# A change to a kernel

A Trainium2 kernel in Tile. Each change is traced through the code before it is run; then its result is given, and at the end why.

## The reference

~~~python
import numpy as np
import jax
import jax.numpy as jnp
def _softmax(x, axis=-1):
    return jax.nn.softmax(x, axis=axis)
def _gelu(x):
    return jax.nn.gelu(x, approximate=True)
def _silu(x):
    return jax.nn.silu(x)
def _sigmoid(x):
    return jax.nn.sigmoid(x)
def _layernorm(x, axis=-1, eps=1e-05):
    m = jnp.mean(x, axis=axis, keepdims=True)
    v = jnp.var(x, axis=axis, keepdims=True)
    return (x - m) / jnp.sqrt(v + eps)
def _scatter_add(tgt, idx, src, axis=0):
    return tgt.at[idx].add(src)
def _segment_sum(src, seg, n):
    return jax.ops.segment_sum(src, seg, n)
kernel_name = 'mk_recurrent_d1_jaxref_r4_cfdb0b'
def setup_inputs(seed: int=0):
    np.random.seed(seed)
    _w = jnp.asarray
    def _L0_attn_setup():
        import jax, jax.numpy as jnp
        import numpy as np
        B, T, D, H = (4, 512, 256, 16)
        HD = D // H
        def l2_norm(x, eps=1e-12):
            return x / jnp.maximum(jnp.linalg.norm(x, axis=-1, keepdims=True), eps)
        key = jax.random.key(seed)
        ks = jax.random.split(key, 11)
        std = 0.02
        w = lambda k, shape: jax.random.normal(k, shape, jnp.float32) * std
        return dict(x=jax.random.normal(ks[0], (B, T, D), jnp.float32), Wq=w(ks[1], (D, D)), Wk=w(ks[2], (D, D)), Wv=w(ks[3], (D, D)), Wgamma=w(ks[4], (D, H)), Wf1=w(ks[5], (D, HD)), Wf2=w(ks[6], (HD, D)), Wog1=w(ks[7], (D, HD)), Wog2=w(ks[8], (HD, D)), norm_w=jnp.ones((D,), jnp.float32), Wo=w(ks[9], (D, D)))
    _L0_attn_in = _L0_attn_setup()
    def _L0_ffn_setup():
        import jax, jax.numpy as jnp
        import numpy as np
        B, S, D = (2, 512, 256)
        E, K, DFF = (8, 2, 4 * 256)
        EPS_GATE = 1e-08
        EPS_LN = 1e-05
        key = jax.random.key(seed)
        ks = jax.random.split(key, 4)
        scaled = lambda k, shape, fan: jax.random.normal(k, shape, jnp.float32) / np.sqrt(fan).astype(np.float32)
        return {'x': jax.random.normal(ks[0], (B, S, D), jnp.float32), 'Wg': scaled(ks[1], (D, E), D), 'bg': jnp.zeros((E,), jnp.float32), 'W1': scaled(ks[2], (E, D, DFF), D), 'b1': jnp.zeros((E, DFF), jnp.float32), 'W2': scaled(ks[3], (E, DFF, D), DFF), 'b2': jnp.zeros((E, D), jnp.float32), 'gamma': jnp.ones((D,), jnp.float32), 'beta': jnp.zeros((D,), jnp.float32)}
    _L0_ffn_in = _L0_ffn_setup()
    _d = {'L0_attn_x': _L0_attn_in['x'], 'L0_attn_Wq': _L0_attn_in['Wq'], 'L0_attn_Wk': _L0_attn_in['Wk'], 'L0_attn_Wv': _L0_attn_in['Wv'], 'L0_attn_Wgamma': _L0_attn_in['Wgamma'], 'L0_attn_Wf1': _L0_attn_in['Wf1'], 'L0_attn_Wf2': _L0_attn_in['Wf2'], 'L0_attn_Wog1': _L0_attn_in['Wog1'], 'L0_attn_Wog2': _L0_attn_in['Wog2'], 'L0_attn_norm_w': _L0_attn_in['norm_w'], 'L0_attn_Wo': _L0_attn_in['Wo'], 'L0_ffn_Wg': _L0_ffn_in['Wg'], 'L0_ffn_bg': _L0_ffn_in['bg'], 'L0_ffn_W1': _L0_ffn_in['W1'], 'L0_ffn_b1': _L0_ffn_in['b1'], 'L0_ffn_W2': _L0_ffn_in['W2'], 'L0_ffn_b2': _L0_ffn_in['b2'], 'L0_ffn_gamma': _L0_ffn_in['gamma'], 'L0_ffn_beta': _L0_ffn_in['beta']}
    _x0 = _d['L0_attn_x']
    _d['L0_attn_x'] = jax.random.normal(jax.random.fold_in(jax.random.key(seed), 1), (8, 512, 256), dtype=_x0.dtype)
    del _x0
    return _d
def reference(L0_attn_x, L0_attn_Wq, L0_attn_Wk, L0_attn_Wv, L0_attn_Wgamma, L0_attn_Wf1, L0_attn_Wf2, L0_attn_Wog1, L0_attn_Wog2, L0_attn_norm_w, L0_attn_Wo, L0_ffn_Wg, L0_ffn_bg, L0_ffn_W1, L0_ffn_b1, L0_ffn_W2, L0_ffn_b2, L0_ffn_gamma, L0_ffn_beta):
    def _L0_attn_ref(x, Wq, Wk, Wv, Wgamma, Wf1, Wf2, Wog1, Wog2, norm_w, Wo):
        import jax, jax.numpy as jnp
        import numpy as np
        B, T, D, H = (4, 512, 256, 16)
        HD = D // H
        def l2_norm(x, eps=1e-12):
            return x / jnp.maximum(jnp.linalg.norm(x, axis=-1, keepdims=True), eps)
        b, n, d = x.shape
        q = jax.nn.silu(x @ Wq)
        k = jax.nn.silu(x @ Wk)
        v = x @ Wv
        log_f = jax.nn.log_sigmoid(x @ Wf1 @ Wf2)
        gamma = -jax.nn.sigmoid(x @ Wgamma)
        q = q.reshape(b, n, H, HD)
        k = l2_norm(k.reshape(b, n, H, HD))
        v = v.reshape(b, n, H, HD)
        gk = log_f.reshape(b, n, H, HD)
        a = k * gamma[..., None] * jnp.exp(gk)
        def step(S, inp):
            qt, kt, vt, at, gkt = inp
            S = S * jnp.exp(gkt)[..., None]
            sab = jnp.einsum('bhk,bhkv->bhv', at, S)
            S = S + kt[..., None] * (sab[..., None, :] + vt[..., None, :])
            ot = jnp.einsum('bhk,bhkv->bhv', qt, S)
            return (S, ot)
        seq = tuple((jnp.moveaxis(t, 1, 0) for t in (q, k, v, a, gk)))
        S0 = jnp.zeros((b, H, HD, HD), x.dtype)
        _, o = jax.lax.scan(step, S0, seq)
        o = jnp.moveaxis(o, 0, 1).reshape(b, n, d)
        o = o * jax.nn.sigmoid(x @ Wog1 @ Wog2)
        mu = o.mean(-1, keepdims=True)
        var = ((o - mu) ** 2).mean(-1, keepdims=True)
        o = (o - mu) * jax.lax.rsqrt(var + 1e-05) * norm_w
        return o @ Wo
    def _L0_ffn_ref(x, Wg, bg, W1, b1, W2, b2, gamma, beta):
        import jax, jax.numpy as jnp
        import numpy as np
        B, S, D = (2, 512, 256)
        E, K, DFF = (8, 2, 4 * 256)
        EPS_GATE = 1e-08
        EPS_LN = 1e-05
        b, s, d = x.shape
        xf = x.reshape(-1, d)
        T = xf.shape[0]
        num_experts = Wg.shape[1]
        logits = xf @ Wg + bg
        w = jax.nn.softmax(logits, axis=-1)
        top_w, top_idx = jax.lax.top_k(w, K)
        top_w = top_w / (top_w.sum(axis=-1, keepdims=True) + EPS_GATE)
        cw = jnp.zeros((T, num_experts), xf.dtype).at[jnp.arange(T)[:, None], top_idx].add(top_w)
        out = jnp.zeros_like(xf)
        for e in range(num_experts):
            h = jax.nn.gelu(xf @ W1[e] + b1[e], approximate=False)
            y = h @ W2[e] + b2[e]
            out = out + cw[:, e:e + 1] * y
        mu = out.mean(axis=-1, keepdims=True)
        var = out.var(axis=-1, keepdims=True)
        out = (out - mu) / jnp.sqrt(var + EPS_LN) * gamma + beta
        return out.reshape(b, s, d)
    x = L0_attn_x
    xn = _layernorm(x, axis=-1)
    s = _L0_attn_ref(xn, L0_attn_Wq, L0_attn_Wk, L0_attn_Wv, L0_attn_Wgamma, L0_attn_Wf1, L0_attn_Wf2, L0_attn_Wog1, L0_attn_Wog2, L0_attn_norm_w, L0_attn_Wo)
    g = _silu(_L0_ffn_ref(xn, L0_ffn_Wg, L0_ffn_bg, L0_ffn_W1, L0_ffn_b1, L0_ffn_W2, L0_ffn_b2, L0_ffn_gamma, L0_ffn_beta))
    x = x + s * g
    return x
_drawn_inputs = setup_inputs
def setup_inputs(seed=0):
    import zlib
    import numpy as np
    out = dict(_drawn_inputs(seed))
    spreads = {'L0_attn_norm_w': (1.0, 0.2),
     'L0_ffn_bg': (0.0, 0.1),
     'L0_ffn_b1': (0.0, 0.365),
     'L0_ffn_b2': (0.0, 0.1),
     'L0_ffn_gamma': (1.0, 0.2),
     'L0_ffn_beta': (0.0, 0.404)}
    factors = {'L0_attn_Wgamma': 8.0,
     'L0_attn_Wf1': 8.0,
     'L0_attn_Wf2': 8.0,
     'L0_attn_Wog1': 8.0,
     'L0_attn_Wog2': 8.0}
    for name, (base, spread) in spreads.items():
        noise = np.random.default_rng([zlib.crc32(name.encode()), seed]).standard_normal(out[name].shape)
        drawn = base * np.exp(spread * noise) if base else spread * noise
        out[name] = jnp.asarray(drawn.astype(out[name].dtype))
    for name, factor in factors.items():
        out[name] = (out[name] * factor).astype(out[name].dtype)
    return out
~~~

## The kernel

This version passes the check below. Parts that the changes do not touch are left out, as marked.

~~~python
from contextlib import ExitStack
import concourse.bass as bass
import concourse.tile as tile
from concourse import mybir
from concourse.masks import make_identity
from concourse._compat import with_exitstack
F32 = mybir.dt.float32
I32 = mybir.dt.int32
AF = mybir.ActivationFunctionType
ALU = mybir.AluOpType
AX = mybir.AxisListType
PSUM = bass.MemoryType.PSUM
DRAM = bass.MemoryType.DRAM
P = 128
NB = 64
CS = [16, 16, 16, 16, 16, 16, 16, 16]
HB = 4
TS = 256
# ... lines 19 to 42 left out
):
    nc = tc.nc
    B, T, D = x.shape
    H = Wgamma.shape[1]
    HD = D // H
    E, _, DFF = W1.shape
    KD = D // P
    NF = DFF // P
    NTB = T // NB
    NP = B * NB // P
    NT = NTB * NP
    HP = P // HD
    SB = HB * HD
    NSB = P // SB
    NX = 2 * NT * P // TS + E - 1
    assert B * H == P and KD == 2 and 2 * NB == P and B * NB == 512 and NP == 4
    assert len(CS) == NTB and NSB <= 4 and 2 * SB <= P
    const = ctx.enter_context(tc.tile_pool(name="const", bufs=1))
    dram = ctx.enter_context(tc.tile_pool(name="dram", bufs=1, space=DRAM))
    ps_c = ctx.enter_context(tc.tile_pool(name="ps_c", bufs=1, space=PSUM))
    ps_p = ctx.enter_context(tc.tile_pool(name="ps_p", bufs=4, space=PSUM))
# ... lines 64 to 77 left out
    nc.vector.tensor_reduce(
        heads,
        ident.rearrange("p (s h k) -> p h s k", h=HB, k=HD),
        AX.XY,
        ALU.add,
    )
    xs_dram = dram.tile([NX * TS, D], F32, name="xs_dram")
    y_dram = dram.tile([NX * TS, D], F32, name="y_dram")
    kqd_d, g_d, og_d, v_d, fq_d, pc_d, kt_d, ro_d, o_d = ([] for _ in range(9))
    for s, C in enumerate(CS):
        for to, shape, name in (
            (kqd_d, [3, P, HD, NB], "kqd"),
            (g_d, [P, NB], "g"),
            (og_d, [HD, B * NB], "og"),
            (v_d, [B // 2, NB, 2, D], "v"),
            (fq_d, [P, HD, 2 * NB], "fq"),
            (pc_d, [P, HD, NB // C], "pc"),
            (kt_d, [NB, P, HD], "kt"),
            (ro_d, [B // 2, NB // C, 2 * C, 2 * D], "ro"),
            (o_d, [P, NB, HD], "o"),
        ):
            to.append(dram.tile(shape, F32, name=f"{name}_{s}"))
    cw = const.tile([P, NT, E], F32, name="cw")
    share = const.tile([P, 2, NT], F32, name="share")
    slot = const.tile([P, 2, NT], I32, name="slot")
    owner = const.tile([P, NX], I32, name="owner")
    bias = const.tile([P, NX, NF], F32, name="bias")
    wo_sb = const.tile([P, KD, D], F32, name="wo_sb")
    wog2_sb = const.tile([HD, D], F32, name="wog2_sb")
    b2_sb = const.tile([E, D], F32, name="b2_sb")
# ... lines 108 to 114 stand in the diff
        return ap.rearrange("(c bb) t d -> bb t c d", bb=2)[bb, s * NB : (s + 1) * NB]
    prologue = ctx.enter_context(ExitStack())
    tokens = prologue.enter_context(tc.tile_pool(name="tokens", bufs=1, side="right"))
    xn = tokens.tile([P, NT, D], F32, name="xn")
    b1T = tokens.tile([P, E * NF], F32, name="b1T")
    projecting = ExitStack()
    setup = projecting.enter_context(tc.tile_pool(name="setup", bufs=2, side="right"))
    def load_weight(name, w, n):
# ... lines 123 to 132 stand in the diff
            nc.vector.bn_stats(st, xt[:, n])
            nc.vector.bn_aggr(mv[:, n], st)
        rstd = setup.tile([P, NP], F32, name="rstd")
        nc.scalar.activation(rstd, mv[:, :, 1], AF.Sqrt, bias=eps)
        nc.vector.reciprocal(rstd, rstd)
        for n in range(NP):
            nc.vector.tensor_scalar(
# ... lines 140 to 148 stand in the diff
        )
    wf2_sb = setup.tile([HD, D], F32, name="wf2_sb", bufs=1)
# ... lines 151 to 161 stand in the diff
            for n in range(NP):
                nc.tensor.transpose(
# ... lines 164 to 169 stand in the diff
                    pg[:, (s * NP + n) * E : (s * NP + n + 1) * E],
                    xT[:, j, n * P : (n + 1) * P],
                    wg_sb[:, j],
# ... lines 173 to 178 stand in the diff
                nc.tensor.matmul(
                    pp[: hi - lo], w[:, j, lo:hi], xT[:, j], start=(j == 0), stop=(j == KD - 1)
                )
            return pp
        def stage():
            return setup.tile([P, B * NB], F32, tag="stage", name="st_p", bufs=4)
        def spread(dst, piece, src):
            rows = dst.rearrange("(b h) k t -> h k b t", h=H)[piece * HP : (piece + 1) * HP]
            nc.sync.dma_start(
                rows.rearrange("h k b t -> (h k) b t"), src.rearrange("p (b t) -> p b t", b=B)
            )
        pfg = project_by(wfg_sb, 0, 64 + HD)
        f1 = setup.tile([HD, B * NB], F32, name="f1", bufs=1)
        nc.scalar.copy(f1, pfg[:HD])
        gs = setup.tile([64 + HD, B * NB], F32, name="gs", bufs=1)
        nc.scalar.activation(gs[32 : 32 + H], pfg[32 : 32 + H], AF.Sigmoid)
        nc.scalar.copy(gs[64:], pfg[64 : 64 + HD])
# ... lines 196 to 200 left out
        for i in range(KD):
# ... lines 202 to 206 left out
        for n, w in ((0, wk_sb), (1, wq_sb)):
            for i in range(KD):
# ... lines 209 to 212 left out
        for n in range(0, NP, 2):
            pv = bank("pv")
            for k in range(2):
                for j in range(KD):
                    nc.tensor.matmul(
                        pv[:, k * D : (k + 1) * D],
                        xT[:, j, (n + k) * P : (n + k + 1) * P],
                        wv_sb[:, j],
                        start=(j == 0),
                        stop=(j == KD - 1),
                    )
# ... lines 224 to 257 stand in the diff
        step = 1
        while step < NT:
            t = gp.tile(shape, F32, tag="sums", name="sums", bufs=2)
            nc.vector.tensor_copy(t[:, :step], sums[-1][:, :step])
            nc.vector.tensor_tensor(
                t[:, step:], sums[-1][:, step:], sums[-1][:, : NT - step], ALU.add
            )
            sums.append(t)
            step *= 2
        upto = sums[-1]
        before = gp.tile(shape, F32, name="before")
        nc.vector.tensor_tensor(before, upto, both, ALU.subtract)
        pr = ps_p.tile([P, 512], F32, tag="ps", name="pr")
        flat = "p n e -> p (n e)"
        nc.tensor.matmul(pr[:, : NT * E], ones, before.rearrange(flat), start=True, stop=False)
        nc.tensor.matmul(pr[:, : NT * E], upper, both.rearrange(flat), start=False, stop=True)
        pn = ps_p.tile([P, 512], F32, tag="ps", name="pn")
        nc.tensor.matmul(pn[:, :E], ones, upto[:, NT - 1], start=True, stop=True)
        full = gp.tile([P, E], F32, name="full")
        whole = gp.tile([P, E], I32, name="whole")
        nc.vector.tensor_scalar_add(full, pn[:, :E], float(TS - 1))
# ... lines 279 to 284 left out
        end = full
        step = 1
        while step < E:
            t = gp.tile([P, E], F32, tag="end", name="end", bufs=2)
            nc.vector.tensor_copy(t[:, :step], end[:, :step])
            nc.vector.tensor_tensor(t[:, step:], end[:, step:], end[:, : E - step], ALU.add)
            end = t
            step *= 2
        base = gp.tile([P, E], F32, name="base")
        nc.vector.tensor_tensor(base, end, full, ALU.subtract)
        row = gp.tile(shape, F32, name="row")
        nc.vector.tensor_tensor(
# ... lines 297 to 299 left out
            ALU.add,
        )
        rowf = gp.tile([P, 2, NT], F32, name="rowf")
        for i, hot in enumerate((hot1, hot2)):
            at = gp.tile(shape, F32, tag="sums", name="at", bufs=2)
            nc.vector.tensor_tensor(at, hot, row, ALU.mult)
            nc.vector.tensor_reduce(rowf[:, i], at, AX.X, ALU.add)
        nc.vector.tensor_copy(slot, rowf)
        first = gp.tile([P, NX], I32, name="first")
        nc.gpsimd.iota(first, [[TS, NX]], base=0, channel_multiplier=0)
        firstf = gp.tile([P, NX], F32, name="firstf")
        nc.vector.tensor_copy(firstf, first)
        tiles = [P, NX, E]
        past = gp.tile(tiles, F32, name="past")
        nc.vector.tensor_tensor(
            past,
            firstf.unsqueeze(2).to_broadcast(tiles),
            end.unsqueeze(1).to_broadcast(tiles),
            ALU.is_ge,
        )
        which = gp.tile([P, NX], F32, name="which")
        nc.vector.tensor_reduce(which, past, AX.X, ALU.add)
        nc.vector.tensor_scalar_min(which, which, float(E - 1))
        nc.vector.tensor_copy(owner, which)
        number = gp.tile([P, E], I32, name="number")
        nc.gpsimd.iota(number, [[1, E]], base=0, channel_multiplier=0)
        numberf = gp.tile([P, E], F32, name="numberf")
        nc.vector.tensor_copy(numberf, number)
        nc.vector.tensor_tensor(
            past,
            which.unsqueeze(2).to_broadcast(tiles),
            numberf.unsqueeze(1).to_broadcast(tiles),
            ALU.is_equal,
        )
        pick = [P, NX, NF, E]
        picked = gp.tile(pick, F32, name="picked")
        nc.vector.tensor_tensor(
            picked,
            past.unsqueeze(2).to_broadcast(pick),
            b1T.rearrange("p (e f) -> p f e", e=E).unsqueeze(1).to_broadcast(pick),
# ... lines 340 to 347 stand in the diff
            rank = gp.tile([P, E], F32, name="rank")
            for e in range(E):
                nc.gpsimd.memset(rank[:, e : e + 1], float(E - e))
            lg = gp.tile(shape, F32, name="lg")
            nc.vector.tensor_tensor(
                lg,
                pg[:, : NT * E].rearrange("p (n e) -> p n e", e=E),
                bg_sb.unsqueeze(1).to_broadcast(shape),
                ALU.add,
            )
            m = gp.tile([P, NT], F32, name="m")
            nc.vector.tensor_reduce(m, lg, AX.X, ALU.max)
            nc.vector.tensor_tensor(lg, lg, wide(m), ALU.subtract)
            w = gp.tile(shape, F32, name="w")
            nc.scalar.activation(w, lg, AF.Exp)
            tot = gp.tile([P, NT], F32, name="tot")
            nc.vector.tensor_reduce(tot, w, AX.X, ALU.add)
            nc.vector.reciprocal(tot, tot)
            nc.vector.tensor_tensor(w, w, wide(tot), ALU.mult)
            def first_of_largest(v, name):
                top = gp.tile([P, NT], F32, name=f"top{name}")
                nc.vector.tensor_reduce(top, v, AX.X, ALU.max)
                hot = gp.tile(shape, F32, name=f"hot{name}")
                nc.vector.tensor_tensor(hot, v, wide(top), ALU.is_equal)
                nc.vector.tensor_tensor(
                    hot, hot, rank.unsqueeze(1).to_broadcast(shape), ALU.mult
                )
                first = gp.tile([P, NT], F32, name=f"first{name}")
                nc.vector.tensor_reduce(first, hot, AX.X, ALU.max)
                nc.vector.tensor_tensor(hot, hot, wide(first), ALU.is_equal)
                return top, hot
            top1, hot1 = first_of_largest(w, "1")
            rest = gp.tile(shape, F32, name="rest")
            nc.vector.scalar_tensor_tensor(rest, hot1, -2.0, w, ALU.mult, ALU.add)
            top2, hot2 = first_of_largest(rest, "2")
            nc.vector.tensor_tensor(cw, hot1, hot2, ALU.add)
            route(gp, wide, hot1, hot2, cw)
            den = gp.tile([P, NT], F32, name="den")
            nc.vector.tensor_tensor(den, top1, top2, ALU.add)
            nc.vector.tensor_scalar_add(den, den, 1e-8)
            nc.vector.reciprocal(den, den)
            nc.vector.tensor_tensor(share[:, 0], top1, den, ALU.mult)
            nc.vector.tensor_tensor(share[:, 1], top2, den, ALU.mult)
            nc.vector.tensor_tensor(cw, cw, w, ALU.mult)
            nc.vector.tensor_tensor(cw, cw, wide(den), ALU.mult)
    def scatter():
        for n in range(NT):
            for i in range(2):
                ins = nc.gpsimd.indirect_dma_start(
                    out=xs_dram[:, :],
                    out_offset=bass.IndirectOffsetOnAxis(ap=slot[:, i, n : n + 1], axis=0),
                    in_=xn[:, n],
                    in_offset=None,
                )
                tc.declare_no_dep(
                    ins.ins, group="scatter", reason="no two tokens have the same row"
                )
                tc.add_to_no_dep_group("scatter", ins.ins)
    def fine(s):
# ... lines 407 to 420 stand in the diff
            for m in shape:
                size *= m
            axes = "abcd"[: len(shape)]
# ... lines 424 to 467 stand in the diff
            fq_d[s].rearrange("(g h) k x -> (h k) g x", h=HP),
# ... lines 469 to 477 stand in the diff
                    Z[:, :, :i, C:],
                    Z[:, :, :i, C:],
                    step[:, 2, i].unsqueeze(2).to_broadcast([P, n, i, HD]),
                    ALU.mult,
                )
                pr = scratch([n, i, HD])
                nc.vector.tensor_tensor(
                    pr,
                    Z[:, :, :i, C:],
                    step[:, 0, i].unsqueeze(2).to_broadcast([P, n, i, HD]),
                    ALU.mult,
                )
                nc.vector.tensor_reduce(A[:, :, i, :i], pr, AX.X, ALU.add)
            pr = scratch([n, i + 1, HD])
            nc.vector.tensor_tensor(
                pr,
                Z[:, :, : i + 1, C:],
                step[:, 1, i].unsqueeze(2).to_broadcast([P, n, i + 1, HD]),
# ... lines 496 to 502 stand in the diff
            nc.vector.tensor_tensor(
                pr,
                Z[:, :, l, l:].unsqueeze(2).to_broadcast([P, n, l, w]),
                A[:, :, l, :l].unsqueeze(3).to_broadcast([P, n, l, w]),
# ... lines 507 to 540 stand in the diff
                        VZ[lo : lo + C],
                        v_d[s][q, at].rearrange("(c i) b d -> i c (b d)", i=C),
                    )
                    nc.sync.dma_start(
                        KT[lo : lo + C],
# ... lines 546 to 555 stand in the diff
                            S[lo : lo + SB, q, m],
                            start=True,
# ... lines 558 to 564 stand in the diff
                ro.rearrange(shape, m=4, v=SB),
                p1.rearrange("p b m v -> p m b v"),
                VZ[:, c % GC].rearrange(shape, m=4, v=SB),
# ... lines 568 to 579 stand in the diff
                                p4[b * SB : (b + 1) * SB, q, m],
                                KT[32 * q : 32 * q + C, c % GC, lo : lo + SB],
                                ro[32 * q : 32 * q + C, lo : lo + SB],
# ... lines 583 to 590 stand in the diff
                        S.rearrange(flat)[:, :, at],
                        p4.rearrange(flat)[:, :, at],
                        heads[:, h : h + 1],
                        dec.rearrange(flat)[:, :, at],
                        ALU.mult,
                        ALU.add,
                    )
                state[0] = S
            if c % 2 == 1:
                for q in range(4):
                    nc.sync.dma_start(
                        ro_d[s][q, c - 1 : c + 1].rearrange("c r d -> r c d"),
                        RO[32 * q : 32 * q + 2 * C],
                    )
            yield
# ... lines 606 to 612 stand in the diff
                ro_d[s][q].rearrange("c r (p v) -> p (c r) v", v=HD),
            )
# ... lines 615 to 621 stand in the diff
                Z[:, :, j, j:C].unsqueeze(3).to_broadcast(shape),
                ro[:, :, j].unsqueeze(2).to_broadcast(shape),
                ALU.mult,
            )
            o = ro[:, :, C + j :]
            nc.vector.tensor_tensor(o, o, pr, ALU.add)
            yield
        nc.sync.dma_start(
# ... lines 630 to 638 stand in the diff
        for s in range(NTB):
            FA, PcF, Z = made
            n = NB // CS[s]
            beside, total = [], 0
            if last is not None:
                beside.append(output(s - 1, last))
                total += output_steps(s - 1)
            if s + 1 < NTB:
                beside.append(fine(s + 1))
# ... lines 648 to 654 stand in the diff
                        done += 1
                    except StopIteration as e:
                        made = e.value
# ... lines 658 to 664 stand in the diff
        nc.sync.dma_start(
            w1, W1[bass.ds(e, 1)].rearrange("o (j p) f -> p (o j) f", p=P)
        )
        w2 = mp.tile([P, NF, D], F32, name="w2")
        nc.sync.dma_start(
            w2, W2[bass.ds(e, 1)].rearrange("o (f p) d -> p (o f) d", p=P)
        )
        xs = mp.tile([P, TS // P, D], F32, name="xs")
        nc.sync.dma_start(
            xs, xs_dram[t * TS : (t + 1) * TS].rearrange("(n p) d -> p n d", p=P)
        )
        return w1, w2, xs
    def ffn_tile(mp, t, w1, w2, xs):
        pt = bank("pt").rearrange("p (j t) -> p j t", j=KD)
        for j in range(KD):
# ... lines 680 to 683 left out
        xT = mp.tile([P, KD, TS], F32, name="xT_s")
        nc.scalar.copy(xT, pt)
        yield
        h = mp.tile([P, NF, TS], F32, name="h")
        for f in range(0, NF, 2):
            ph = bank("ph").rearrange("p (k t) -> p k t", k=2)
            for k in range(2):
                for j in range(KD):
                    nc.tensor.matmul(
                        ph[:, k],
                        w1[:, j, (f + k) * P : (f + k + 1) * P],
                        xT[:, j],
                        start=(j == 0),
                        stop=(j == KD - 1),
# ... lines 698 to 701 left out
            yield
        py = bank("py").rearrange("p (n d) -> p n d", d=D)
        for n in range(TS // P):
            for f in range(NF):
                nc.tensor.matmul(
# ... lines 707 to 710 left out
                    stop=(f == NF - 1),
                )
            yield
        y = mp.tile([P, TS // P, D], F32, name="y", bufs=1)
        nc.scalar.copy(y, py)
        nc.sync.dma_start(
            y_dram[t * TS : (t + 1) * TS].rearrange("(n p) d -> p n d", p=P), y
        )
        yield
    def combine(fp, s):
        g = fp.tile([P, NP, D], F32, tag=f"gate{s}", name="gate", bufs=1)
        mv = fp.tile([P, NP, 2], F32, name="mv_g")
        for i in range(NP):
# ... lines 724 to 730 stand in the diff
            ys = []
            for k in range(2):
                y = fp.tile([P, D], F32, name=f"y{k}", bufs=2)
                nc.gpsimd.indirect_dma_start(
                    out=y,
                    out_offset=None,
# ... lines 737 to 739 left out
                ys.append(y)
            nc.vector.scalar_tensor_tensor(
                g[:, i], ys[0], share[:, 0, n : n + 1], pb2[:, :D], ALU.mult, ALU.add
            )
            nc.vector.scalar_tensor_tensor(
                g[:, i], ys[1], share[:, 1, n : n + 1], g[:, i], ALU.mult, ALU.add
            )
            st = fp.tile([P, 6], F32, name="st_g", bufs=4)
            nc.vector.bn_stats(st, g[:, i])
            nc.vector.bn_aggr(mv[:, i], st)
        rstd = fp.tile([P, NP], F32, name="rstd_g")
        nc.scalar.activation(rstd, mv[:, :, 1], AF.Sqrt, bias=eps)
        nc.vector.reciprocal(rstd, rstd)
        for i in range(NP):
            nc.vector.tensor_scalar(
                g[:, i], g[:, i], mv[:, i, 0:1], rstd[:, i : i + 1], ALU.subtract, ALU.mult
            )
        wide = [P, NP, D]
        nc.vector.tensor_tensor(g, g, gam_sb.unsqueeze(1).to_broadcast(wide), ALU.mult)
        nc.vector.tensor_tensor(g, g, bet_sb.unsqueeze(1).to_broadcast(wide), ALU.add)
        nc.scalar.activation(g, g, AF.Silu)
        return g
    def finish(fp, s, g):
        xt = fp.tile([P, NP, D], F32, name="xt_f")
        for bb in range(2):
            nc.sync.dma_start(xt[bb * NB : (bb + 1) * NB], rows_of(x, s, bb))
        og1 = fp.tile([HD, B * NB], F32, name="og1", bufs=1)
        nc.sync.dma_start(og1, og_d[s])
        o = fp.tile([P, NP, H, HD], F32, name="o_f")
        for b in range(B):
            lo = (b % 2) * NB
            nc.sync.dma_start(
                o[lo : lo + NB, b // 2], o_d[s][b * H : (b + 1) * H].rearrange("h t v -> t h v")
            )
        o = o.rearrange("p n h v -> p n (h v)")
        mv = fp.tile([P, NP, 2], F32, name="mv_f")
        for i in range(0, NP, 2):
            p2 = bank("p2").rearrange("p (n d) -> p n d", n=2)
            for k in range(2):
# ... lines 779 to 785 stand in the diff
                st = fp.tile([P, 6], F32, name="st_f", bufs=4)
                nc.vector.bn_stats(st, o[:, i + k])
                nc.vector.bn_aggr(mv[:, i + k], st)
        rstd = fp.tile([P, NP], F32, name="rstd_f")
        nc.scalar.activation(rstd, mv[:, :, 1], AF.Sqrt, bias=eps)
        nc.vector.reciprocal(rstd, rstd)
        for i in range(NP):
            nc.vector.tensor_scalar(
                o[:, i], o[:, i], mv[:, i, 0:1], rstd[:, i : i + 1], ALU.subtract, ALU.mult
            )
        for i in range(0, NP, 2):
            pz = bank("pz").rearrange("p (n j t) -> p n j t", n=2, j=KD)
            for k in range(2):
                for j in range(KD):
                    nc.tensor.transpose(pz[:, k, j], o[:, i + k, j * P : (j + 1) * P], ident)
            zT = fp.tile([P, 2, KD, P], F32, name="zT", bufs=1)
            nc.scalar.copy(zT, pz)
            po = bank("po").rearrange("p (n d) -> p n d", n=2)
            for k in range(2):
                for j in range(KD):
                    nc.tensor.matmul(
# ... lines 807 to 846 stand in the diff
    'L0_ffn_bg', 'L0_ffn_W1', 'L0_ffn_b1', 'L0_ffn_W2', 'L0_ffn_b2', 'L0_ffn_gamma', 'L0_ffn_beta',
]
_OUTS = [((8, 512, 256), 'float32')]
def kernel(**inputs):
    import numpy as _np
# ... lines 852 to 857 left out
    for name in _INS:
        a = _np.ascontiguousarray(inputs[name])
        arrays[f"in_{name}_dram"] = a
        args.append(nc.dram_tensor(f"in_{name}_dram", a.shape, _mybir.dt.from_np(a.dtype), kind="ExternalInput").ap())
    for i, (shape, dtype) in enumerate(_OUTS):
        dt = _mybir.dt.from_np(_np.dtype(dtype))
        args.append(nc.dram_tensor(f"out_{i}_dram", shape, dt, kind="ExternalOutput").ap())
# ... lines 865 to 869 left out
~~~

## The check

Each version is built for the chip and then run in the instruction-level simulator with its race detector on. The run must end, and the outputs must be finite and agree with the reference within bounds. A version can fail by a data race, a semaphore race, a deadlock, NaN or inf, wrong values, a read of memory that it has not written, or a refusal by the build. The simulator fills memory that was never written with NaN and refuses most reads of bytes that still belong to an earlier tile. Tile gives a tile its slot at its first write; tiles of one tag take their slots in the order in which the code first writes them, while other ready work may be reordered; a deadlock over slots is found when the kernel is built.

## Change 1, to the kernel above

~~~diff
--- before.py
+++ after.py
@@ -108,7 +108,7 @@
     gam_sb = const.tile([P, D], F32, name="gam_sb")
     bet_sb = const.tile([P, D], F32, name="bet_sb")
     bg_sb = const.tile([P, E], F32, name="bg_sb")
-    sp = ctx.enter_context(tc.tile_pool(name="scan", bufs=2))
+    sp = ctx.enter_context(tc.tile_pool(name="inner", bufs=2))
     PC = ps_c.tile([P, 4, 4, P], F32, name="PC")
     nc.vector.memset(PC, 0.0)
     def rows_of(ap, s, bb):
@@ -123,10 +123,13 @@
         t = setup.tile([P, KD, n], F32, name=name, bufs=1)
         nc.sync.dma_start(t, w.rearrange("(j p) n -> p j n", p=P))
         return t
+    def load_tokens(s):
+        for bb in range(2):
+            nc.sync.dma_start(
+                xn[bb * NB : (bb + 1) * NB, s * NP : (s + 1) * NP], rows_of(x, s, bb)
+            )
     def norm(s):
         xt = xn[:, s * NP : (s + 1) * NP]
-        for bb in range(2):
-            nc.sync.dma_start(xt[bb * NB : (bb + 1) * NB], rows_of(x, s, bb))
         mv = setup.tile([P, NP, 2], F32, name="mv")
         for n in range(NP):
             st = setup.tile([P, 6], F32, name="st", bufs=4)
@@ -140,9 +143,9 @@
                 xt[:, n], xt[:, n], mv[:, n, 0:1], rstd[:, n : n + 1],
                 ALU.subtract, ALU.mult,
             )
-    norm(0)
     wfg_sb = setup.tile([P, KD, 64 + HD], F32, name="wfg_sb", bufs=1)
     nc.gpsimd.memset(wfg_sb, 0.0)
+    load_tokens(0)
     for lo, w in ((0, Wf1), (32, Wgamma), (64, Wog1)):
         nc.sync.dma_start(
             wfg_sb[:, :, lo : lo + HD], w.rearrange("(j p) n -> p j n", p=P)
@@ -151,11 +154,22 @@
     nc.sync.dma_start(wf2_sb, Wf2)
     wk_sb = load_weight("wk_sb", Wk, D)
     wq_sb = load_weight("wq_sb", Wq, D)
+    wg_sb = load_weight("wg_sb", Wg, E)
+    load_tokens(1)
     wv_sb = load_weight("wv_sb", Wv, D)
-    wg_sb = load_weight("wg_sb", Wg, E)
+    for s in range(2, NTB):
+        load_tokens(s)
     nc.sync.dma_start(bg_sb, bg.partition_broadcast(P))
+    b1r = setup.tile([E * NF, P], F32, name="b1r", bufs=1)
+    nc.sync.dma_start(b1r, b1.rearrange("e (f p) -> (e f) p", p=P))
+    zero = setup.tile([P, 2 * D], F32, name="zero", bufs=1)
+    nc.gpsimd.memset(zero, 0.0)
+    rows = xs_dram.rearrange("(n p r) d -> p n (r d)", p=P, r=2)
+    for i in range(0, NX, 13):
+        to = rows[:, i : i + 13]
+        nc.sync.dma_start(to, zero.unsqueeze(1).to_broadcast(list(to.shape)))
     pg = bank("pg")
-    def project(s):
+    def transposed(s):
         xT = setup.tile([P, KD, B * NB], F32, name="xT")
         for j in range(KD):
             pt = bank("pt")
@@ -164,6 +178,8 @@
                     pt[:, n * P : (n + 1) * P], xn[:, s * NP + n, j * P : (j + 1) * P], ident
                 )
             nc.scalar.copy(xT[:, j], pt)
+        return xT
+    def logits(s, xT):
         for n in range(NP):
             for j in range(KD):
                 nc.tensor.matmul(
@@ -173,6 +189,7 @@
                     start=(j == 0),
                     stop=(j == KD - 1),
                 )
+    def project(s, xT):
         def project_by(w, lo, hi):
             pp = bank("pp")
             for j in range(KD):
@@ -224,34 +241,19 @@
             st = stage()
             nc.scalar.copy(st, pv)
             for bb in range(2):
-                nc.sync.dma_start(
+                nc.scalar.dma_start(
                     v_d[s][n : n + 2, :, bb].rearrange("c t d -> t c d"),
                     st[bb * NB : (bb + 1) * NB].rearrange("p (c d) -> p c d", c=2),
                 )
-    project(0)
-    for s in range(1, NTB):
+    for s in range(NTB):
         norm(s)
-        project(s)
-    zero = setup.tile([P, 2 * D], F32, name="zero", bufs=1)
-    nc.gpsimd.memset(zero, 0.0)
-    rows = xs_dram.rearrange("(n p r) d -> n p (r d)", p=P, r=2)
-    for i in range(NX):
-        nc.sync.dma_start(rows[i], zero)
-    b1r = setup.tile([E * NF, P], F32, name="b1r", bufs=1)
-    nc.sync.dma_start(b1r, b1.rearrange("e (f p) -> (e f) p", p=P))
+        xT = transposed(s)
+        logits(s, xT)
+        if s == 0:
+            project(s, xT)
     pb = bank("pb")
     nc.tensor.transpose(pb[:, : E * NF], b1r, ident[: E * NF, : E * NF])
     nc.vector.tensor_copy(b1T, pb[:, : E * NF])
-    nc.sync.dma_start(wog2_sb, Wog2)
-    nc.sync.dma_start(b2_sb, b2)
-    nc.sync.dma_start(gam_sb, gamma.partition_broadcast(P))
-    nc.sync.dma_start(bet_sb, beta.partition_broadcast(P))
-    nc.sync.dma_start(wo_sb, Wo.rearrange("(j p) n -> p j n", p=P))
-    nw_sb = setup.tile([P, KD], F32, name="nw_sb", bufs=1)
-    for j in range(KD):
-        nc.sync.dma_start(nw_sb[:, j : j + 1], norm_w[j * P : (j + 1) * P].unsqueeze(1))
-    for j in range(KD):
-        nc.vector.tensor_scalar_mul(wo_sb[:, j], wo_sb[:, j], nw_sb[:, j : j + 1])
     def route(gp, wide, hot1, hot2, both):
         shape = [P, NT, E]
         sums = [both]
@@ -340,8 +342,8 @@
             ALU.mult,
         )
         nc.vector.tensor_reduce(bias, picked, AX.X, ALU.add)
-    def gate(pg):
-        with tc.tile_pool(name="gate", bufs=1, side="right") as gp:
+    def gate(gp, pg):
+        if True:
             shape = [P, NT, E]
             def wide(t):
                 return t.unsqueeze(2).to_broadcast(shape)
@@ -407,14 +409,18 @@
         C = CS[s]
         n = NB // C
         W = C + HD
-        raw = sp.tile([P, 3, HD, NB], F32, name="raw", bufs=1)
+        raw = sp.tile([P, 3, HD, NB], F32, tag="raw", name="raw", bufs=1)
         nc.sync.dma_start(
             raw.rearrange("p n k t -> p n (k t)"), kqd_d[s].rearrange("n p k t -> p n (k t)")
         )
         g = sp.tile([P, NB], F32, name="g")
         nc.sync.dma_start(g, g_d[s])
-        k, d = raw[:, 0], raw[:, 2]
-        pk = "p k t -> p t k"
+        yield True
+        X = sp.tile([P, 3, NB, HD], F32, name="X", bufs=1)
+        for m in range(3):
+            nc.scalar.copy(X[:, m], raw[:, m].rearrange("p k t -> p t k"))
+        yield True
+        k, d = X[:, 0], X[:, 2]
         def scratch(shape):
             t = sp.tile([P, 32 * NB], F32, tag="scratch", name="scratch", bufs=1)
             size = 1
@@ -424,44 +430,48 @@
             return t[:, :size].rearrange(
                 f"p ({' '.join(axes)}) -> p {' '.join(axes)}", **dict(zip(axes, shape))
             )
-        sq = scratch([HD, NB])
-        nc.scalar.activation(sq, k, AF.Square)
+        sq = scratch([NB, HD])
+        nc.vector.tensor_tensor(sq, k, k, ALU.mult)
         rn = sp.tile([P, NB], F32, name="rn")
-        nc.vector.tensor_reduce(rn, sq.rearrange(pk), AX.X, ALU.add)
+        nc.vector.tensor_reduce(rn, sq, AX.X, ALU.add)
         nc.vector.tensor_scalar_max(rn, rn, 1e-24)
         nc.scalar.activation(rn, rn, AF.Sqrt)
+        dc = d.rearrange("p (c i) k -> p c i k", i=C)
+        dec = sp.tile([P, n, C, HD], F32, name="dec", bufs=1)
+        nc.vector.tensor_copy(dec[:, :, 0], dc[:, :, 0])
+        for i in range(1, C):
+            nc.vector.tensor_tensor(dec[:, :, i], dec[:, :, i - 1], dc[:, :, i], ALU.mult)
         nc.vector.reciprocal(rn, rn)
+        yield True
         Z = sp.tile([P, n, C, W], F32, name="Z")
+        tk = [P, NB, HD]
         nc.vector.tensor_tensor(
             Z.rearrange("p c j w -> p (c j) w")[:, :, C:],
-            k.rearrange(pk),
-            rn.unsqueeze(2).to_broadcast([P, NB, HD]),
+            k,
+            rn.unsqueeze(2).to_broadcast(tk),
             ALU.mult,
         )
-        yield
         nc.vector.scalar_tensor_tensor(g, g, -1.0, rn, ALU.mult, ALU.mult)
-        nc.vector.tensor_tensor(k, k, g.unsqueeze(1).to_broadcast([P, HD, NB]), ALU.mult)
+        nc.vector.tensor_tensor(k, k, g.unsqueeze(2).to_broadcast(tk), ALU.mult)
         nc.vector.tensor_tensor(k, k, d, ALU.mult)
-        yield
-        dc = d.rearrange("p k (c i) -> p k c i", i=C)
-        dec = sp.tile([P, HD, n, C], F32, name="dec", bufs=1)
-        nc.vector.tensor_copy(dec[:, :, :, 0], dc[:, :, :, 0])
-        for i in range(1, C):
-            nc.vector.tensor_tensor(dec[:, :, :, i], dec[:, :, :, i - 1], dc[:, :, :, i], ALU.mult)
+        yield True
         pcs = sp.tile([P, HD, n], F32, name="pcs")
-        nc.vector.tensor_copy(pcs, dec[:, :, :, C - 1])
+        nc.vector.tensor_copy(pcs.rearrange("p k c -> p c k"), dec[:, :, C - 1])
         nc.sync.dma_start(pc_d[s], pcs)
-        yield
-        fq = sp.tile([P, HD * n, 2, C], F32, name="fq", bufs=1)
+        aq = scratch([2, NB, HD])
         nc.vector.tensor_tensor(
-            fq.rearrange("p x a i -> p a x i"),
-            raw[:, 0:2].rearrange("p a k (c i) -> p a (k c) i", i=C),
-            dec.rearrange("p k c i -> p (k c) i")
-            .unsqueeze(1)
-            .to_broadcast([P, 2, HD * n, C]),
+            aq.rearrange("p a t k -> p a (t k)"),
+            X[:, 0:2].rearrange("p a t k -> p a (t k)"),
+            dec.rearrange("p c i k -> p (c i k)").unsqueeze(1).to_broadcast([P, 2, HD * NB]),
             ALU.mult,
         )
-        nc.sync.dma_start(fq_d[s], fq.rearrange("p (k c) a i -> p k (c a i)", k=HD))
+        fq = sp.tile([P, HD, n, 2, C], F32, tag="raw", name="fq", bufs=1)
+        for m in range(2):
+            nc.scalar.copy(
+                fq[:, :, :, m].rearrange("p k c i -> p c i k"),
+                aq[:, m].rearrange("p (c i) k -> p c i k", i=C),
+            )
+        nc.sync.dma_start(fq_d[s], fq.rearrange("p k c a i -> p k (c a i)"))
         FA = sp.tile([P, 2 * B, n, 2 * C], F32, name="FA")
         nc.sync.dma_start(
             FA.rearrange("p g c i -> p g (c i)"),
@@ -469,9 +479,9 @@
         )
         PcF = sp.tile([P, 2 * B, n], F32, name="PcF")
         nc.sync.dma_start(PcF, pc_d[s].rearrange("(g h) k c -> (h k) g c", h=HP))
-        yield
+        yield True
         A = sp.tile([P, n, C, C], F32, name="A", bufs=1)
-        step = raw.rearrange("p n k (c i) -> p n i c k", i=C)
+        step = X.rearrange("p n (c i) k -> p n i c k", i=C)
         for i in range(C):
             if i:
                 nc.vector.tensor_tensor(
@@ -496,7 +506,7 @@
                 ALU.mult,
             )
             nc.vector.tensor_reduce(Z[:, :, : i + 1, i], pr, AX.X, ALU.add)
-            yield
+            yield True
         for l in range(C - 1, 0, -1):
             w = W - l
             pr = scratch([n, l, w])
@@ -507,34 +517,36 @@
                 ALU.mult,
             )
             nc.vector.tensor_tensor(Z[:, :, :l, l:], Z[:, :, :l, l:], pr, ALU.add)
-            yield
+            yield True
         nc.sync.dma_start(
             kt_d[s].rearrange("t p k -> p t k"), Z.rearrange("p c j w -> p (c j) w")[:, :, C:]
         )
-        yield
+        yield True
         return FA, PcF, Z
     def fine_steps(s):
         return 5 + 2 * CS[s]
-    S = sp.tile([P, 4, 4, SB], F32, name="S")
-    nc.vector.memset(S, 0.0)
-    state = [S]
     GC = 4
-    vz = []
-    for i in range(2):
-        t = sp.tile([P, GC, 2 * D], F32, name=f"vz{i}", bufs=1)
-        nc.gpsimd.memset(t, 0.0)
-        vz.append(t)
-    loads = [0]
+    state, vz, cp, loads = [], [], [], [0]
+    def open_chain(pool):
+        cp.append(pool)
+        S = pool.tile([P, 4, 4, SB], F32, name="S")
+        nc.vector.memset(S, 0.0)
+        state.append(S)
+        for i in range(2):
+            t = pool.tile([P, GC, 2 * D], F32, name=f"vz{i}", bufs=1)
+            nc.gpsimd.memset(t, 0.0)
+            vz.append(t)
     def chain(s, FA, PcF):
         C = CS[s]
         n = NB // C
         p1 = PC[:, :NSB, :, P // 2 : P // 2 + SB]
         p4 = PC[:, :, :, :SB]
+        flat = "p q m v -> p (q m) v"
         for c in range(n):
             if c % GC == 0:
                 VZ = vz[loads[0] % 2]
                 loads[0] += 1
-                KT = sp.tile([P, GC, 2 * D], F32, name="KT")
+                KT = cp[0].tile([P, GC, 2 * D], F32, name="KT")
                 for q in range(4):
                     lo, at = 32 * q, slice(c * C, (c + GC) * C)
                     nc.sync.dma_start(
@@ -546,10 +558,10 @@
                         kt_d[s][at, 32 * q : 32 * q + 32].rearrange("(c i) p k -> i c (p k)", i=C),
                     )
             S = state[0]
-            for q in range(4):
-                for b in range(NSB):
-                    lo = b * SB
-                    for m in range(4):
+            for m in range(4):
+                for q in range(4):
+                    for b in range(NSB):
+                        lo = b * SB
                         nc.tensor.matmul(
                             p1[32 * q : 32 * q + 2 * C, b, m],
                             FA[lo : lo + SB, 4 * q + m, c],
@@ -558,7 +570,7 @@
                             stop=True,
                         )
             if c % 2 == 0:
-                RO = sp.tile([P, 2, 2 * D], F32, name="RO")
+                RO = cp[0].tile([P, 2, 2 * D], F32, name="RO")
             ro = RO[:, c % 2]
             shape = "p (m b v) -> p m b v"
             nc.vector.tensor_tensor(
@@ -568,12 +580,15 @@
                 ALU.add,
             )
             if not (s == NTB - 1 and c == n - 1):
-                dec = sp.tile([P, 4, 4, SB], F32, name="sdec", bufs=1)
-                for q in range(4):
-                    for m in range(4):
-                        nc.scalar.mul(dec[:, q, m], S[:, q, m], PcF[:, 4 * q + m, c : c + 1])
-                for q in range(4):
-                    for m in range(4):
+                dec = cp[0].tile([P, 4, 4, SB], F32, name="sdec", bufs=1)
+                nc.gpsimd.tensor_tensor(
+                    dec.rearrange(flat),
+                    S.rearrange(flat),
+                    PcF[:, :, c].unsqueeze(2).to_broadcast([P, 16, SB]),
+                    ALU.mult,
+                )
+                for m in range(4):
+                    for q in range(4):
                         for b in range(NSB):
                             lo = m * P + b * SB
                             nc.tensor.matmul(
@@ -583,8 +598,7 @@
                                 start=True,
                                 stop=True,
                             )
-                S = sp.tile([P, 4, 4, SB], F32, name="S")
-                flat = "p q m v -> p (q m) v"
+                S = cp[0].tile([P, 4, 4, SB], F32, name="S")
                 for h in range(HB):
                     at = slice(h * HD, (h + 1) * HD)
                     nc.vector.scalar_tensor_tensor(
@@ -606,7 +620,7 @@
     def output(s, Z):
         C = CS[s]
         n = NB // C
-        ro = sp.tile([P, n, 2 * C, HD], F32, name="ro", bufs=1)
+        ro = cp[0].tile([P, n, 2 * C, HD], F32, name="ro", bufs=1)
         for q in range(4):
             nc.sync.dma_start(
                 ro[32 * q : 32 * q + 32].rearrange("p c r v -> p (c r) v"),
@@ -615,7 +629,7 @@
         yield
         for j in range(C):
             shape = [P, n, C - j, HD]
-            pr = sp.tile([P, NB * HD], F32, tag="scratch_o", name="scratch_o", bufs=1)
+            pr = cp[0].tile([P, NB * HD], F32, tag="scratch_o", name="scratch_o", bufs=1)
             pr = pr[:, : n * (C - j) * HD].rearrange("p (c i v) -> p c i v", c=n, v=HD)
             nc.vector.tensor_tensor(
                 pr,
@@ -630,9 +644,11 @@
             o_d[s].rearrange("p (c i) v -> p c (i v)", i=C),
             ro[:, :, C:].rearrange("p c i v -> p c (i v)"),
         )
+        written.append(s)
         yield
     def output_steps(s):
         return CS[s] + 2
+    written = []
     def scan():
         made = yield from fine(0)
         last = None
@@ -648,7 +664,7 @@
                 total += fine_steps(s + 1)
             done = 0
             for c, _ in enumerate(chain(s, FA, PcF)):
-                yield
+                yield s
                 while beside and (done < total * (c + 1) / n or c == n - 1):
                     try:
                         next(beside[0])
@@ -658,7 +674,7 @@
                         beside.pop(0)
             last = Z
         for _ in output(NTB - 1, last):
-            pass
+            yield NTB
     def load_tile(mp, t):
         e = nc.sync.value_load(owner[0:1, t : t + 1], min_val=0, max_val=E - 1)
         w1 = mp.tile([P, KD, DFF], F32, name="w1")
@@ -724,7 +740,7 @@
             n = s * NP + i
             pc = bank("pc")
             nc.tensor.transpose(pc[:E, :P], cw[:, n, :], ident)
-            cwT = fp.tile([E, P], F32, name="cwT")
+            cwT = fp.tile([E, P], F32, name="cwT", bufs=1)
             nc.scalar.copy(cwT, pc[:E, :P])
             pb2 = bank("pb2")
             nc.tensor.matmul(pb2[:, :D], cwT, b2_sb, start=True, stop=True)
@@ -779,7 +795,7 @@
                 nc.tensor.matmul(
                     p2[:, k], og1[:, (i + k) * P : (i + k + 1) * P], wog2_sb, start=True, stop=True
                 )
-            sg = fp.tile([P, 2, D], F32, name="sg")
+            sg = fp.tile([P, 2, D], F32, name="sg", bufs=1)
             nc.scalar.activation(sg, p2, AF.Sigmoid)
             nc.vector.tensor_tensor(o[:, i : i + 2], o[:, i : i + 2], sg, ALU.mult)
             for k in range(2):
@@ -807,40 +823,63 @@
                         po[:, k], zT[:, k, j], wo_sb[:, j], start=(j == 0), stop=(j == KD - 1)
                     )
             nc.vector.tensor_tensor(g[:, i : i + 2], po, g[:, i : i + 2], ALU.mult)
+            yield
         nc.vector.tensor_tensor(xt, xt, g, ALU.add)
         for bb in range(2):
             nc.sync.dma_start(rows_of(out, s, bb), xt[bb * NB : (bb + 1) * NB])
+    with tc.tile_pool(name="gate", bufs=1) as gp:
+        gate(gp, pg)
+    scatter()
+    steps = scan()
+    total = fine_steps(0) + sum(NB // C for C in CS)
+    done = 0
+    for s in range(1, NTB):
+        project(s, transposed(s))
+        while done < fine_steps(0) * s / (NTB - 1):
+            next(steps, None)
+            done += 1
+    nc.sync.dma_start(wog2_sb, Wog2)
+    nc.sync.dma_start(b2_sb, b2)
+    nc.sync.dma_start(gam_sb, gamma.partition_broadcast(P))
+    nc.sync.dma_start(bet_sb, beta.partition_broadcast(P))
+    nc.sync.dma_start(wo_sb, Wo.rearrange("(j p) n -> p j n", p=P))
+    nw_sb = setup.tile([P, KD], F32, name="nw_sb", bufs=1)
+    for j in range(KD):
+        nc.sync.dma_start(nw_sb[:, j : j + 1], norm_w[j * P : (j + 1) * P].unsqueeze(1))
+    for j in range(KD):
+        nc.vector.tensor_scalar_mul(wo_sb[:, j], wo_sb[:, j], nw_sb[:, j : j + 1])
     projecting.close()
-    gate(pg)
-    scatter()
     prologue.close()
     def experts(mp):
         ahead = load_tile(mp, 0)
         for t in range(NX):
             now, ahead = ahead, load_tile(mp, t + 1) if t + 1 < NX else None
             yield from ffn_tile(mp, t, *now)
-    steps = scan()
-    total = fine_steps(0) + sum(NB // C for C in CS)
+    open_chain(ctx.enter_context(tc.tile_pool(name="chain", bufs=2)))
     with tc.tile_pool(name="moe", bufs=2, side="right") as mp:
-        done, due = 0, 0.0
-        for _ in range(fine_steps(0)):
-            next(steps, None)
-            done += 1
-        per_piece = (total - done) / (NX * 8 * 1.1)
+        due = 0.0
+        per_piece = (total - done) / (NX * 8) * 0.72
+        first = done
         for _ in experts(mp):
             due += per_piece
-            while done - fine_steps(0) < due:
+            while done - first < due:
                 next(steps, None)
                 done += 1
     with tc.tile_pool(name="fin", bufs=2, side="right") as fp:
         gates = []
+        ended = 0
+        pieces = None
         for s in range(NTB):
             gates.append(combine(fp, s))
             next(steps, None)
-        for _ in steps:
-            pass
-        for s in range(NTB):
-            finish(fp, s, gates[s])
+        going = True
+        while ended < NTB:
+            if going:
+                going = next(steps, None) is not None
+            if ended < len(written) or not going:
+                pieces = pieces or finish(fp, ended, gates[ended])
+                if next(pieces, "end") == "end":
+                    pieces, ended = None, ended + 1
 _INS = [
     'L0_attn_x', 'L0_attn_Wq', 'L0_attn_Wk', 'L0_attn_Wv', 'L0_attn_Wgamma', 'L0_attn_Wf1',
     'L0_attn_Wf2', 'L0_attn_Wog1', 'L0_attn_Wog2', 'L0_attn_norm_w', 'L0_attn_Wo', 'L0_ffn_Wg',
~~~

### Trace

1. Hunks in order.
- `sp` is renamed `inner`.
- Token loads move into `load_tokens`, all issued early; `b1r` and the `xs_dram` zero fill move up, as three DMAs of 13 blocks.
- `project` splits into `transposed`, `logits`, `project`; `v_d` stores go to the ACT queue.
- The first loop runs norm, transpose and logits for all s, `project` only for s=0.
- `gate` takes a pool, now on the left side.
- `fine`: new `X` [P,3,64,16], time-major; `fq` joins tag `raw` (bufs=1); `aq` uses `scratch`; one more yield.
- `S`, `vz`, `KT`, `RO`, `sdec`, `ro`, `scratch_o` move to a new pool `chain`.
- `p1` and `p4` matmul loops are reordered; `sdec` becomes one GpSimd multiply.
- `written` is added; `cwT` and `sg` get bufs=1; `finish` becomes a generator.
- The driver is rewritten; the late weight loads move after `fine(0)`.

2. Is every moved read preceded by its writer? `load_tokens(0..7)` fill all 32 columns of `xn` before `norm(s)`, which runs once per s. The second `transposed(s)` only reads. `logits` fills `pg` columns 0..255 before `gate`. `b1T` and `bg_sb` are written before `gate(gp, pg)`. `wog2_sb`, `b2_sb`, `gam_sb`, `bet_sb` are first read in `combine` and `finish`, and `wo_sb` in the `tensor_scalar_mul` with `nw_sb`, all after their loads; `nw_sb` is taken before `projecting.close()`. No gap.

3. Zero fill. NX = 2·32·128/256 + 7 = 39, so i = 0, 13, 26 cover blocks 0..38. Each destination element is named once. The source steps 0 in a middle dim; the Trainium skill, "DMA: Bandwidth & Descriptors", allows a source to repeat. The no-dep group holds only the scatter DMAs, so the fill stays ordered before them. The same page lists ACT as an HWDGE queue for plain copies, which covers the `v_d` stores.

4. Can `chain` start before `open_chain`, with `cp` and `state` empty? Yields in `fine`: 5 up front, 16, 15, then 1, total 37 = `5 + 2 * CS[s]`. The old body had 36 against the same constant, so its 37th step entered `chain`; the added yield removes that. The driver runs while `done < 37*s/7`: s=1 gives 6 steps, s=4 gives 22, s=7 gives 37.0, so 37. The generator rests on the last yield of `fine(0)`. Of what `project` writes, `fine(0)` reads only `kqd_d[0]`, `g_d[0]`, written by `project(0, xT)`; `fine(1)` starts after all projections.

5. Values in `fine`. `X[:, m]` is [t,k]. `rn` reduces over k. `dec[:, :, i]` is the running product over i of the untouched `d`. `Z[..., C:]` takes `k*rn` before `k` is overwritten with `k*g*d`. `pcs` "p k c -> p c k" matches `dec[:, :, C-1]` [c,k]. `aq` needs 2·64·16 = 2048 = `32 * NB` elements and fits exactly. `fq[:, :, :, m]` as [c,i,k] matches `aq[:, m]`, and the stored "k (c a i)" equals the old layout. `step[:, 0..2, i]` is [c,k] of a, q, d. The algebra is unchanged.

6. Slots. Tag `raw`: `raw` is last read by the three copies into `X`, and `step` now views `X`, so the slot is free when `fq` is first written. The next `raw` load waits on the store of `fq` only. `scratch`: `sq`, `aq`, then `pr`; `aq` is read by the two ACT copies, which need only that `raw` slot. PSUM: the body of `bank` is left out; `pg`, `pr`, `pn` are three tiles against bufs=4. `xT` has one live tile at a time. No cycle appears.

7. Reordered matmuls. `PC` [P,4,4,128] fp32 has one 2 KiB bank per first index. The Trainium skill, "PSUM — Partial Sum Buffer", forbids different row tiles writing one bank together. `p1`: rows `b*64` write bank b, for m=0,q=0 as for m=3,q=3. `p4`: rows `32*q` write bank q. Each bank sees one row tile per phase. Between phases, `p4` reads `ro` (made from `p1`) and the next `p1` reads `S` (made from `p4`). Outputs are disjoint, and `p1` is printed with `start=True`; the `p4` context lines show the same.

8. GpSimd multiply. `dec`, `S`, `PcF` are SBUF, fp32, from partition 0. Flat index (q m) = 4q+m matches `PcF[:, :, c]`, broadcast over 64. Its Pool neighbours are the `vz` memsets and the gathers in `combine`, none feeding it. Its inputs come from DVE and a DMA, both tracked tiles.

9. Tail. `total - done` = 32; over 312 pieces `due` reaches 23.04, so 24 steps, plus 8 beside `combine`: 32, resting at s=7, c=3 with `written` = 0..5. The next step drains `output(6)` and enters `output(7)`, which gives 18 yields; `written.append(7)` follows the `o_d[7]` store. `finish(k)` starts only with k < len(written) or after the scan ends. `yield s` with s=0 is not None. Each `finish` takes three `next` calls, and the loop ends at `ended` = 8.

10. Space, limit about 208 KiB per the Trainium skill, "SBUF — State Buffer".
- `const` printed: 1024+256+256+160+1248+2048+4096+32 = 9120. Lines 64–77 are left out; `ident`, `ones`, `upper` at 512 each plus `heads`, `eps` suggest about 1600, so 10720.
- `inner`: 12288+12288+8192+4096+16384+16384+4096+2048 = 75776.
- `chain`: 8192+16384+16384+8192+4096+8192+4096 = 65536.
- Gate phase: 10720+75776, tokens about 32 KiB, setup about 31, gate about 22: near 169 KiB.
- `moe`: 16384+16384+4096+4096+16384+2048 = 59392; total 211424.
- `fin`: 32768+512+4096+8192+2048+8192+2048+2048+512 small = 60416; total 212448, about 400 B under.
The passing version peaked at 210912 by the same count. Growth is 4096 − 2560 = 1536 B; without the two bufs=1 cuts the sum would be 215008.

11. Weighing. No unwritten read, index error, bank conflict or slot cycle follows from the printed lines. The one near fault is space in the `fin` phase, a refusal at build, and the count fits by about 400 B with `const` partly estimated. The riskiest new access is `fq` written into the `raw` slot, closed by `step = X.rearrange(...)`; next is entering `chain` early, closed by 37 yields against 37 steps. The version is expected to pass, with H the likeliest alternative.

Verdict before the run: it passes the check (chance of passing: 70 in 100).

### Result

The version passed the check.

## Why change 1 passed

A near version produced NaN or inf:

~~~text
NonfiniteError: xs_dram_79 has 60160 nan elements, 91.796875%
~~~

From that version to this one:

~~~diff
--- before.py
+++ after.py
@@ -163,4 +163,10 @@
     b1r = setup.tile([E * NF, P], F32, name="b1r", bufs=1)
     nc.sync.dma_start(b1r, b1.rearrange("e (f p) -> (e f) p", p=P))
+    zero = setup.tile([P, 2 * D], F32, name="zero", bufs=1)
+    nc.gpsimd.memset(zero, 0.0)
+    rows = xs_dram.rearrange("(n p r) d -> p n (r d)", p=P, r=2)
+    for i in range(0, NX, 13):
+        to = rows[:, i : i + 13]
+        nc.sync.dma_start(to, zero.unsqueeze(1).to_broadcast(list(to.shape)))
     pg = bank("pg")
     def transposed(s):
~~~

The change moves the zero fill of `xs_dram` forward and reshapes it, and the pass depends on that fill being complete. `xs_dram` has `NX * TS` = 39·256 = 9984 rows. `scatter` writes 2·32·128 = 8192 of them, so 1792 padding rows have no other writer, while `load_tile` reads whole tiles, `xs_dram[t * TS : (t + 1) * TS]`, for every t. The lines that keep it right are `for i in range(0, NX, 13)` with `to = rows[:, i : i + 13]`: i = 0, 13, 26 cover blocks 0 to 38, each 256 rows. The fill is traced before `scatter()`, and the `scatter` group holds only the indirect DMAs, so Tile orders them after it.

The near version lacks exactly these lines. By the check's rule, unwritten memory holds NaN, and the message finds it in `xs_dram_79`. Recounted, 60160 / 0.91796875 = 65536 = 256·256, one tile, with 235 rows unwritten and 21 written: likely an expert's last, mostly padded tile. The passing kernel was protected by `nc.sync.dma_start(rows[i], zero)`. On a chip (not run) the padding rows would likely stay apart, since `combine` likely gathers only rows named in `slot` (its offset lines are left out).

The trace in hindsight. Step 3 decided it: NX = 39, three DMAs covering blocks 0 to 38, ordered before the scatter. It checked coverage without naming the 1792 padding rows that `load_tile` reads, which the near run exposes. Step 6 rested on the left-out body of `bank`; step 4 took the writes of `kqd_d[0]` and `g_d[0]` from lines of `project` that are left out; step 10 guessed about 1600 B of `const` and estimated the gate phase, so its margin of about 400 B is not exact. The result settles that the build finds space and no slot cycle; it settles nothing about the chip.

To carry over. When a DRAM buffer is filled by a scatter and then read in whole tiles, count the rows the scatter leaves unwritten, and after any move or reshape of the fill check that it covers every block and is traced before the scatter.
